# A change to a kernel

A Trainium2 kernel in Tile for eight cores. Each change is traced through the code before it is run; then its result is given, and at the end why.

## The inputs

From the reference program:

~~~python
kernel_name = 'mk_conv_preact_d4_conv_nchw512_r2_dc5b54'
~~~

The reference program's inputs, by name, type and shape, before any split over the cores:

~~~text
x: bfloat16 [32, 256, 28, 28]
L0_conv_gate_w: bfloat16 [8, 256]
L0_conv_gate_b: bfloat16 [8]
L0_conv_expert_w: bfloat16 [8, 256, 256]
L1_conv_dw_w: bfloat16 [256, 1, 3, 3]
L1_conv_dw_b: bfloat16 [256]
L1_conv_bn1_g: bfloat16 [256]
L1_conv_bn1_b: bfloat16 [256]
L1_conv_bn1_m: bfloat16 [256]
L1_conv_bn1_v: bfloat16 [256]
L1_conv_pw_w: bfloat16 [256, 256, 1, 1]
L1_conv_pw_b: bfloat16 [256]
L1_conv_bn2_g: bfloat16 [256]
L1_conv_bn2_b: bfloat16 [256]
L1_conv_bn2_m: bfloat16 [256]
L1_conv_bn2_v: bfloat16 [256]
L2_conv_Wqkv: bfloat16 [256, 768]
L2_conv_bqkv: bfloat16 [768]
L2_conv_Wln: bfloat16 [256, 256]
L2_conv_bln: bfloat16 [256]
~~~

## The kernel

This version passes the check below.

~~~python
import numpy as np
import ml_dtypes
import concourse.tile as tile
from concourse import mybir
BF = mybir.dt.bfloat16
F32 = mybir.dt.float32
AF = mybir.ActivationFunctionType
OP = mybir.AluOpType
AX = mybir.AxisListType
NBIG = 16
NI = 4
HW = 784
P = 128
def input_shard_spec():
    return {"x": (("core_a", "core_b", "hbm"), None, None, None)}
def kernel(tc, ins, outs):
    nc = tc.nc
    V, S, G, T = nc.vector, nc.scalar, nc.gpsimd, nc.tensor
    out = outs[0]
    x = ins["x"]
    ident_np = np.eye(P, dtype=np.float32).astype(ml_dtypes.bfloat16)
    grp = np.zeros((P, P), np.float32)
    for i in range(0, P, 8):
        grp[i:i + 8, i:i + 8] = 1.0 / (8 * HW)
    ident_d = nc.inline_tensor(ident_np, name="c_ident")
    grp_d = nc.inline_tensor(grp, name="c_grp")
    with tc.sbuf_pool(name="cst", bufs=1) as cst, \
         tc.sbuf_pool(name="wk", bufs=2) as wk, \
         tc.sbuf_pool(name="sml", bufs=4) as sml, tc.sbuf_pool(name="rcvp", bufs=1) as rcvp, \
         tc.psum_pool(name="ps", bufs=3) as pp, \
         tc.psum_pool(name="pss", bufs=2) as pps:
        ppt = pps
        xs = []
        for i in range(NI):
            xt = cst.tile([P, 2, HW], BF, name=f"x{i}")
            xs.append(xt)
        def load_x(i, eng):
            eng.dma_start(out=xs[i][:], in_=x[i].rearrange("(k p) h w -> p k (h w)", p=P))
        load_x(0, nc.sync)
        grp_t = cst.tile([P, P], F32, name="grp_t")
        nc.scalar.dma_start(out=grp_t[:], in_=grp_d[:])
        ident = cst.tile([P, P], BF, name="ident")
        nc.scalar.dma_start(out=ident[:], in_=ident_d[:])
        gw = cst.tile([8, 256], BF, name="gw")
        nc.scalar.dma_start(out=gw[:], in_=ins["L0_conv_gate_w"][:, :])
        gbr = cst.tile([1, 8], BF, name="gbr")
        nc.scalar.dma_start(out=gbr[:], in_=ins["L0_conv_gate_b"][:].rearrange("(o k) -> o k", o=1))
        ew = cst.tile([P, 8, 2, 256], BF, name="ew")
        ewr = ins["L0_conv_expert_w"][:, :, :].rearrange("k (c p) i -> p k c i", p=P)
        for c in range(2):
            nc.sync.dma_start(out=ew[:, 4 * c:4 * c + 4], in_=ewr[:, 4 * c:4 * c + 4])
        load_x(1, nc.sync)
        dww = cst.tile([P, 2, 9], BF, name="dww")
        nc.gpsimd.dma_start(out=dww[:], in_=ins["L1_conv_dw_w"][:, :, :, :].rearrange("(k p) a b c -> p k (a b c)", p=P))
        pvn = ["L1_conv_dw_b", "L1_conv_bn1_g", "L1_conv_bn1_b", "L1_conv_bn1_m", "L1_conv_bn1_v",
               "L1_conv_pw_b", "L1_conv_bn2_g", "L1_conv_bn2_b", "L1_conv_bn2_m", "L1_conv_bn2_v", "L2_conv_bln"]
        pvb = cst.tile([P, len(pvn) + 3, 2], BF, name="pvb")
        for j, n in enumerate(pvn):
            nc.gpsimd.dma_start(out=pvb[:, j, :], in_=ins[n][:].rearrange("(k p) -> p k", p=P))
        nj = len(pvn)
        nc.gpsimd.dma_start(out=pvb[:, nj:nj + 3, :], in_=ins["L2_conv_bqkv"][:].rearrange("(j k p) -> p j k", p=P, k=2))
        pww = cst.tile([P, 2, 256], BF, name="pww")
        nc.sync.dma_start(out=pww[:], in_=ins["L1_conv_pw_w"][:, :, :, :].rearrange("(c p) i a b -> p c (i a b)", p=P))
        wqkv = cst.tile([P, 2, 768], BF, name="wqkv")
        nc.sync.dma_start(out=wqkv[:], in_=ins["L2_conv_Wqkv"][:, :].rearrange("(c p) o -> p c o", p=P))
        wln = cst.tile([P, 2, 256], BF, name="wln")
        nc.sync.dma_start(out=wln[:], in_=ins["L2_conv_Wln"][:, :].rearrange("(c p) o -> p c o", p=P))
        bkr = cst.tile([1, 256], BF, name="bkr")
        nc.sync.dma_start(out=bkr[:], in_=ins["L2_conv_bqkv"][256:512].rearrange("(o k) -> o k", o=1))
        load_x(2, nc.sync)
        load_x(3, nc.sync)
        ones_f = cst.tile([P, P], F32, name="ones_f")
        V.memset(ones_f[:], 1.0)
        ones_b = cst.tile([P, P], BF, name="ones_b")
        V.memset(ones_b[:], 1.0)
        eps_t = cst.tile([P, 1], F32, name="eps_t")
        V.memset(eps_t[:], 1e-5)
        zer = cst.tile([P, 64], BF, name="zer")
        V.memset(zer[:], 0.0)
        ks_t = cst.tile([P, 8], F32, name="ks_t")
        for j in range(8):
            V.memset(ks_t[:, j:j + 1], float(j + 1))
        def ps2(rows=P):
            t = pp.tile([P, 2, 512], F32, name="mm", tag="mm")
            return t
        def psm(shape):
            t = pps.tile([P, 512], F32, name="sm", tag="sm")
            return t[:shape[0], :shape[1]]
        def st(shape, name, dt=F32):
            return sml.tile(shape, dt, name=name)
        def gn(stats):
            ps = psm([P, 4])
            T.matmul(ps, lhsT=grp_t[:], rhs=stats[:], start=True, stop=True)
            mv = st([P, 4], "mv")
            V.tensor_copy(mv[:], ps)
            var = st([P, 2], "var")
            V.tensor_tensor(var[:], mv[:, 0:2], mv[:, 0:2], OP.mult)
            V.tensor_tensor(var[:], mv[:, 2:4], var[:], OP.subtract)
            sd = st([P, 2], "sd")
            S.activation(sd[:], var[:], AF.Sqrt, bias=eps_t[:])
            a = st([P, 2], "a")
            V.reciprocal(a[:], sd[:])
            b = st([P, 2], "b")
            V.scalar_tensor_tensor(b[:], mv[:, 0:2], -1.0, a[:], OP.mult, OP.mult)
            return a, b, mv
        def interior(t, k):
            return t[:, k, 1:29, 2:30]
        def int4(t, k):
            return t[:, k, 1:29, 2:30].rearrange("p (u r) c -> p u r c", u=2)
        def pshalf4(ps):
            return ps[:, :, 0:392].rearrange("p u (r c) -> p u r c", c=28)
        def split2(t):
            v = t[:, 0:514]
            import copy
            ap = v[:, 0:256].rearrange("p (c n) -> p c n", c=2)
            return strided(ap, 386)
        def strided(ap, step):
            l = [list(d) for d in ap.ap]
            l[1][0] = step
            return type(ap)(tensor=ap.tensor, offset=ap.offset, ap=l)
        def border(t, m):
            for k in range(2):
                G.tensor_scalar(t[:, k, 0:30:29, 1:31], zer[:, 0:60].rearrange("p (a b) -> p a b", a=2), m[:, k:k + 1], None, OP.add)
                G.tensor_scalar(t[:, k, 1:29, 1:31:29], zer[:, 0:56].rearrange("p (a b) -> p a b", b=2), m[:, k:k + 1], None, OP.add)
        def junkt():
            return wk.tile([P, HW], BF, name="junk", bufs=2)
        def big(name, shape):
            n = int(np.prod(shape[1:]))
            t = wk.tile([P, 1920], BF, name=name, tag="big", bufs=NBIG)
            v = t[:shape[0], 0:n]
            if len(shape) == 3:
                return v.rearrange("p (a b) -> p a b", a=shape[1])
            return v.rearrange("p (a b c) -> p a b c", a=shape[1], b=shape[2])
        gwT = cst.tile([P, 2, 8], F32, name="gwT")
        gbf = cst.tile([1, 8], F32, name="gbf")
        def setup0():
            for c in range(2):
                pt = pps.tile([P, 512], BF, name="smb", tag="sm")
                T.transpose(pt[:, 0:8], gw[:, c * P:(c + 1) * P], ident[0:8, 0:8])
                V.tensor_copy(gwT[:, c, :], pt[:, 0:8])
            V.tensor_copy(gbf[:], gbr[:])
        def stage0(i, env):
            xt = xs[i]
            stt = st([P, 4], "stats0")
            bst = st([P, 2, 2, 6], "bst")
            bag = st([P, 2, 2], "bag")
            for k in range(2):
                for u in range(2):
                    V.bn_stats(bst[:, k, u, :], xt[:, k, u * 392:(u + 1) * 392])
                V.bn_aggr(bag[:, k, :], bst[:, k, :, :])
            V.tensor_scalar(stt[:, 0:2], bag[:, :, 0], float(HW), None, OP.mult)
            V.tensor_tensor(stt[:, 2:4], bag[:, :, 0], bag[:, :, 0], OP.mult)
            V.tensor_tensor(stt[:, 2:4], stt[:, 2:4], bag[:, :, 1], OP.add)
            V.tensor_scalar(stt[:, 2:4], stt[:, 2:4], float(HW), None, OP.mult)
            a, b, mv = gn(stt)
            pl = st([P, 2], "pl")
            V.tensor_tensor(pl[:], stt[:, 0:2], a[:], OP.mult)
            V.scalar_tensor_tensor(pl[:], pl[:], 1.0 / HW, b[:], OP.mult, OP.add)
            plb = wk.tile([P, 2, P], F32, name="plb")
            for k in range(2):
                V.tensor_scalar(plb[:, k, :], ones_f[:], pl[:, k:k + 1], None, OP.mult)
            pz = psm([P, 8])
            T.matmul(pz, lhsT=plb[:, 0, :], rhs=gwT[:, 0, :], start=True, stop=False)
            T.matmul(pz, lhsT=plb[:, 1, :], rhs=gwT[:, 1, :], start=False, stop=False)
            T.matmul(pz, lhsT=ones_f[0:1, :], rhs=gbf[0:1, :], start=False, stop=True)
            z = st([P, 8], "z")
            V.tensor_copy(z[:], pz)
            zs = st([P, 8], "zs")
            V.max(zs[:], z[:])
            cum = st([P, 8], "cum")
            V.tensor_tensor_scan(cum[:], ones_f[:, 0:8], zs[:], 0.0, OP.mult, OP.add)
            kz = st([P, 8], "kz")
            V.tensor_tensor(kz[:], zs[:], ks_t[:], OP.mult)
            sup = st([P, 8], "sup")
            nk = st([P, 1], "nk")
            V.scalar_tensor_tensor(sup[:], kz[:], 1.0, cum[:], OP.add, OP.is_gt, accum_out=nk[:])
            sz = st([P, 8], "sz")
            ck = st([P, 1], "ck")
            V.tensor_tensor_reduce(sz[:], sup[:], zs[:], 1.0, 0.0, OP.mult, OP.add, accum_out=ck[:])
            rn = st([P, 1], "rn")
            V.reciprocal(rn[:], nk[:])
            tau = st([P, 1], "tau")
            V.tensor_scalar(tau[:], ck[:], -1.0, rn[:], OP.add, OP.mult)
            g = st([P, 8], "g")
            V.tensor_scalar(g[:], z[:], tau[:], 0.0, OP.subtract, OP.max)
            gI = wk.tile([P, 8, P], BF, name="gI")
            for j in range(8):
                V.tensor_scalar(gI[:, j, :], ident[:], g[:, j:j + 1], None, OP.mult)
            pw_ = ps2()
            weT = wk.tile([P, 2, 256], BF, name="weT")
            for ic in range(2):
                for oc in range(2):
                    for j in range(8):
                        T.matmul(pw_[:, ic, oc * P:(oc + 1) * P], lhsT=ew[:, j, oc, ic * P:(ic + 1) * P],
                                 rhs=gI[:, j, :], start=(j == 0), stop=(j == 7))
                S.activation(weT[:, ic, :], pw_[:, ic, 0:256], AF.Identity, scale=a[:, ic:ic + 1])
            yield
            nm = st([P, 2], "nm", BF)
            V.tensor_scalar(nm[:], mv[:, 0:2], -1.0, None, OP.mult)
            pb = psm([P, 2])
            for oc in range(2):
                for ic in range(2):
                    T.matmul(pb[:, oc:oc + 1], lhsT=weT[:, ic, oc * P:(oc + 1) * P], rhs=nm[:, ic:ic + 1],
                             start=(ic == 0), stop=(ic == 1))
            bias = st([P, 2], "bias0")
            V.tensor_copy(bias[:], pb)
            x1p = env["x1p"] = big("x1p", [P, 2, 30, 32])
            st1 = st([P, 4], "stats1")
            for oc in range(2):
                ps = ps2()
                for ic in range(2):
                    for u in range(2):
                        T.matmul(ps[:, u, 0:392], lhsT=weT[:, ic, oc * P:(oc + 1) * P],
                                 rhs=xt[:, ic, u * 392:(u + 1) * 392], start=(ic == 0), stop=(ic == 1))
                V.scalar_tensor_tensor(int4(x1p, oc), pshalf4(ps), bias[:, oc:oc + 1],
                                       xt[:, oc, :].rearrange("p (u r c) -> p u r c", u=2, c=28),
                                       OP.add, OP.add, accum_out=st1[:, oc:oc + 1])
                S.activation(junkt()[:].rearrange("p (r c) -> p r c", c=28), interior(x1p, oc), AF.Square,
                             accum_out=st1[:, 2 + oc:3 + oc])
            env["st1"] = st1
            yield
        dwD = cst.tile([P, 18, P], BF, name="dwD")
        pwT = cst.tile([P, 2, 256], BF, name="pwT")
        pv = cst.tile([P, nj + 3, 2], F32, name="pv")
        cc = cst.tile([P, 8, 2], F32, name="cc")
        DWT = float(np.nextafter(np.float32(4.0), np.float32(0)))
        PWT = float(np.nextafter(np.float32(0.001), np.float32(0)))
        def setup1():
            dwf = cst.tile([P, 2, 9], F32, name="dwf")
            V.tensor_copy(dwf[:], dww[:])
            for k in range(2):
                for t in range(9):
                    V.tensor_scalar(dwD[:, k * 9 + t, :], ident[:], dwf[:, k, t:t + 1], None, OP.mult)
            for ic in range(2):
                pt = pps.tile([P, 512], BF, name="smb", tag="sm")
                for oc in range(2):
                    T.transpose(pt[:, oc * P:(oc + 1) * P], pww[:, oc, ic * P:(ic + 1) * P], ident[:])
                V.tensor_copy(pwT[:, ic, :], pt[:, 0:256])
            V.tensor_copy(pv[:], pvb[:])
            dwb, g1, b1, m1, v1, pwb, g2, b2, m2, v2 = [pv[:, j, :] for j in range(10)]
            sd = cst.tile([P, 2, 2], F32, name="sd12")
            S.activation(sd[:, 0, :], v1, AF.Sqrt, bias=eps_t[:])
            S.activation(sd[:, 1, :], v2, AF.Sqrt, bias=eps_t[:])
            V.reciprocal(sd[:], sd[:])
            V.tensor_tensor(cc[:, 0, :], sd[:, 0, :], g1, OP.mult)
            V.tensor_tensor(cc[:, 3, :], sd[:, 1, :], g2, OP.mult)
            sm_ = cst.tile([P, 2], F32, name="dwsum")
            V.tensor_reduce(sm_[:], dwf[:], AX.X, OP.add)
            V.tensor_tensor(cc[:, 1, :], cc[:, 0, :], sm_[:], OP.mult)
            V.tensor_tensor(cc[:, 2, :], dwb, m1, OP.subtract)
            V.tensor_tensor(cc[:, 2, :], cc[:, 2, :], cc[:, 0, :], OP.mult)
            V.tensor_tensor(cc[:, 2, :], cc[:, 2, :], b1, OP.add)
            V.tensor_tensor(cc[:, 4, :], pwb, m2, OP.subtract)
            V.tensor_tensor(cc[:, 4, :], cc[:, 4, :], cc[:, 3, :], OP.mult)
            V.tensor_tensor(cc[:, 4, :], cc[:, 4, :], b2, OP.add)
            V.tensor_scalar(cc[:, 5, :], cc[:, 4, :], -PWT, None, OP.add)
        def stage1(i, env):
            st1 = env["st1"]
            x1p = env["x1p"]
            a, b, mv = gn(st1)
            border(x1p, mv)
            s1 = st([P, 2], "s1")
            V.tensor_tensor(s1[:], a[:], cc[:, 0, :], OP.mult)
            bb = st([P, 2], "bb")
            V.tensor_tensor(bb[:], b[:], cc[:, 1, :], OP.mult)
            V.tensor_tensor(bb[:], bb[:], cc[:, 2, :], OP.add)
            bt = st([P, 2], "bt")
            V.tensor_scalar(bt[:], bb[:], -DWT, None, OP.add)
            h = big("h", [P, 2, HW])
            ind = st([P, 2], "ind")
            for k in range(2):
                ps = ps2()
                for t in range(9):
                    dy, dx = t // 3, t % 3
                    for u in range(2):
                        T.matmul(ps[:, u, 0:392], lhsT=dwD[:, k * 9 + t, :],
                                 rhs=x1p[:, k, 14 * u + dy:14 * u + dy + 14, 1 + dx:29 + dx],
                                 start=(t == 0), stop=(t == 8))
                S.activation(junkt()[:].rearrange("p (u n) -> p u n", u=2), ps[:, :, 0:392], AF.Relu,
                             bias=bt[:, k:k + 1], scale=s1[:, k:k + 1], accum_out=ind[:, k:k + 1])
                S.activation(h[:, k, :].rearrange("p (u n) -> p u n", u=2), ps[:, :, 0:392], AF.Relu,
                             bias=bb[:, k:k + 1], scale=s1[:, k:k + 1])
            yield
            msk = st([P, 2], "msk")
            V.tensor_scalar(msk[:], ind[:], 0.0, None, OP.is_gt)
            pwm = wk.tile([P, 2, 256], BF, name="pwm")
            for k in range(2):
                V.tensor_scalar(pwm[:, k, :], pwT[:, k, :], msk[:, k:k + 1], None, OP.mult)
            ind2 = st([P, 2], "ind2")
            msk2 = st([P, 2], "msk2")
            r = big("r", [P, 2, HW])
            x2 = big("x2", [P, 2, HW])
            st2 = st([P, 4], "stats2")
            for oc in range(2):
                ps = ps2()
                for k in range(2):
                    for u in range(2):
                        T.matmul(ps[:, u, 0:392], lhsT=pwm[:, k, oc * P:(oc + 1) * P],
                                 rhs=h[:, k, u * 392:(u + 1) * 392], start=(k == 0), stop=(k == 1))
                S.activation(junkt()[:].rearrange("p (u n) -> p u n", u=2), ps[:, :, 0:392], AF.Relu,
                             bias=cc[:, 5, oc:oc + 1], scale=cc[:, 3, oc:oc + 1], accum_out=ind2[:, oc:oc + 1])
                S.activation(r[:, oc, :].rearrange("p (u n) -> p u n", u=2), ps[:, :, 0:392], AF.Relu,
                             bias=cc[:, 4, oc:oc + 1], scale=cc[:, 3, oc:oc + 1])
                V.tensor_scalar(msk2[:, oc:oc + 1], ind2[:, oc:oc + 1], 0.0, None, OP.is_gt)
                V.scalar_tensor_tensor(x2[:, oc, :].rearrange("p (r c) -> p r c", c=28),
                                       r[:, oc, :].rearrange("p (r c) -> p r c", c=28), msk2[:, oc:oc + 1],
                                       interior(x1p, oc), OP.mult, OP.add, accum_out=st2[:, oc:oc + 1])
                S.activation(junkt()[:], x2[:, oc, :], AF.Square, accum_out=st2[:, 2 + oc:3 + oc])
            env["x2"], env["st2"] = x2, st2
            yield
        wq = cst.tile([P, 2, 256], BF, name="wq")
        wkv = cst.tile([P, 2, 512], BF, name="wkv")
        wvT = cst.tile([P, 2, 256], BF, name="wvT")
        bqc = cst.tile([P, 2], F32, name="bqc")
        bkc = cst.tile([1, 256], BF, name="bkc")
        bvl = cst.tile([P, 256], F32, name="bvl")
        bout = cst.tile([P, 2], F32, name="bout")
        def setup2():
            rs = cst.tile([P, 2, 2], F32, name="rs")
            V.tensor_reduce(rs[:], wqkv[:, :, 0:512].rearrange("p c (j o) -> p c j o", j=2), AX.X, OP.add)
            V.tensor_scalar(rs[:], rs[:], 1.0 / 256, None, OP.mult)
            for c in range(2):
                V.tensor_scalar(wq[:, c, :], wqkv[:, c, 0:256], rs[:, c, 0:1], None, OP.subtract)
                V.tensor_scalar(wkv[:, c, 0:128], wqkv[:, c, 384:512], rs[:, c, 1:2], None, OP.subtract)
                V.tensor_scalar(wkv[:, c, 128:256], wqkv[:, c, 256:384], rs[:, c, 1:2], None, OP.subtract)
            for d in range(2):
                pt = pps.tile([P, 512], BF, name="smb", tag="sm")
                for c in range(2):
                    T.transpose(pt[:, c * P:(c + 1) * P], wqkv[:, c, 512 + d * P:512 + (d + 1) * P], ident[:])
                V.tensor_copy(wvT[:, d, :], pt[:, 0:256])
            for c in range(2):
                ps = psm([P, 256])
                for d in range(2):
                    T.matmul(ps, lhsT=wvT[:, d, c * P:(c + 1) * P], rhs=wln[:, d, :], start=(d == 0), stop=(d == 1))
                V.tensor_copy(wkv[:, c, 256:512], ps)
            bvb = cst.tile([P, 2, P], BF, name="bvb")
            for d in range(2):
                V.tensor_scalar(bvb[:, d, :], ones_b[:], pv[:, nj + 2, d:d + 1], None, OP.mult)
            ps = psm([P, 256])
            for d in range(2):
                T.matmul(ps, lhsT=bvb[:, d, :], rhs=wln[:, d, :], start=(d == 0), stop=(d == 1))
            V.tensor_copy(bvl[:], ps)
            ps = psm([P, 2])
            for e in range(2):
                for d in range(2):
                    T.matmul(ps[:, e:e + 1], lhsT=wln[:, d, e * P:(e + 1) * P], rhs=pvb[:, nj + 2, d:d + 1],
                             start=(d == 0), stop=(d == 1))
            V.tensor_tensor(bout[:], ps, pv[:, 10, :], OP.add)
            ps = psm([P, 2])
            T.matmul(ps, lhsT=ones_f[:], rhs=pv[:, nj, :], start=True, stop=True)
            bm = cst.tile([P, 3], F32, name="bm")
            V.tensor_reduce(bm[:, 0:1], ps, AX.X, OP.add)
            V.tensor_scalar(bm[:, 0:1], bm[:, 0:1], -1.0 / 256, None, OP.mult)
            V.tensor_scalar(bqc[:], pv[:, nj, :], bm[:, 0:1], None, OP.add)
            V.tensor_reduce(bm[0:1, 1:2], bkr[:], AX.X, OP.add)
            V.tensor_scalar(bm[0:1, 1:2], bm[0:1, 1:2], -1.0 / 256, None, OP.mult)
            V.tensor_scalar(bkc[0:1, 0:128], bkr[0:1, 128:256], bm[0:1, 1:2], None, OP.add)
            V.tensor_scalar(bkc[0:1, 128:256], bkr[0:1, 0:128], bm[0:1, 1:2], None, OP.add)
        def stage2(i, env):
            x2, st2 = env["x2"], env["st2"]
            a, b, mv = gn(st2)
            xn = big("xn", [P, 2, HW])
            for k in range(2):
                V.tensor_scalar(xn[:, k, :], x2[:, k, :], a[:, k:k + 1], b[:, k:k + 1], OP.mult, OP.add)
            kvr = wk.tile([112, 7, 514], BF, name="kvr")
            G.memset(kvr[:, :, 384:386], 1.0)
            k2 = big("k2", [112, 7, 256])
            k2s = st([112, 8], "k2s")
            for t in range(7):
                ps = ppt.tile([112, 512], F32, name="tk", tag="sm")
                T.matmul(ps[:], lhsT=xn[:, 0, t * 112:(t + 1) * 112], rhs=wkv[:, 0, :], start=True, stop=False)
                T.matmul(ps[:, 0:256], lhsT=ones_b[0:1, 0:112], rhs=bkc[0:1, :], start=False, stop=False,
                         skip_group_check=True)
                T.matmul(ps[:], lhsT=xn[:, 1, t * 112:(t + 1) * 112], rhs=wkv[:, 1, :], start=False, stop=True)
                S.activation(k2[:, t, :], ps[:, 0:256], AF.Square, accum_out=k2s[:, t:t + 1])
                V.tensor_copy(kvr[:, t, 128:384], ps[:, 256:512])
            rk = st([112, 8], "rk")
            V.tensor_scalar(rk[:, 0:7], k2s[:, 0:7], 1e-7, None, OP.add)
            V.reciprocal(rk[:, 0:7], rk[:, 0:7])
            for t in range(7):
                V.tensor_scalar(split2(kvr[:, t, :]), k2[:, t, :].rearrange("p (c n) -> p c n", c=2),
                                rk[:, t:t + 1], None, OP.mult)
            q2 = big("q2", [P, 2, HW])
            q4 = big("q4", [P, 2, HW])
            for c in range(2):
                ps = ps2()
                for ci in range(2):
                    for u in range(2):
                        T.matmul(ps[:, u, 0:392], lhsT=wq[:, ci, c * P:(c + 1) * P],
                                 rhs=xn[:, ci, u * 392:(u + 1) * 392], start=(ci == 0), stop=(ci == 1))
                S.activation(q2[:, c, :].rearrange("p (u n) -> p u n", u=2), ps[:, :, 0:392], AF.Square,
                             bias=bqc[:, c:c + 1])
                V.tensor_tensor(q4[:, c, :], q2[:, c, :], q2[:, c, :], OP.mult)
            pq = psm([112, 8])
            for t in range(7):
                for c in range(2):
                    T.matmul(pq[:, t:t + 1], lhsT=q4[:, c, t * 112:(t + 1) * 112], rhs=ones_b[:, 0:1],
                             start=(c == 0), stop=(c == 1))
            sq = st([112, 8], "sq")
            S.activation(sq[:, 0:7], pq[:, 0:7], AF.Sqrt)
            V.tensor_scalar(sq[:, 0:7], sq[:, 0:7], 1e-19, None, OP.max)
            V.reciprocal(sq[:, 0:7], sq[:, 0:7])
            rqb = wk.tile([112, 7, P], BF, name="rqb")
            for t in range(7):
                V.tensor_scalar(rqb[:, t, :], ones_b[0:112, :], sq[:, t:t + 1], None, OP.mult)
            ps = ps2()
            for t in range(7):
                T.matmul(ps[:, t // 4, (t % 4) * 112:(t % 4 + 1) * 112], lhsT=rqb[:, t, :], rhs=ident[0:112, 0:112],
                         start=True, stop=True)
            rq = wk.tile([P, HW], BF, name="rq")
            S.activation(rq[:, 0:448], ps[:, 0, 0:448], AF.Identity)
            S.activation(rq[:, 448:784], ps[:, 1, 0:336], AF.Identity)
            for c in range(2):
                V.tensor_tensor(q2[:, c, :], q2[:, c, :], rq[:], OP.mult)
            yield
            ps = ps2()
            for t in range(7):
                T.matmul(ps[:, 0, 0:386], lhsT=kvr[:, t, 386:514], rhs=kvr[:, t, 128:514], start=(t == 0), stop=(t == 6))
                T.matmul(ps[:, 1, 0:385], lhsT=kvr[:, t, 0:128], rhs=kvr[:, t, 0:385], start=(t == 0), stop=(t == 6))
            offs = [(258, 0, 256), (0, 128, 384)]
            nsq = st([P, 2], "nsq")
            kvf = wk.tile([P, 2, 256], F32, name="kvf")
            kvw = wk.tile([P, 2, 256], BF, name="kvw")
            csum = st([P, 2], "csum")
            jk2 = wk.tile([P, P], F32, name="jk2")
            for c in range(2):
                d0, v0, s0 = offs[c]
                V.tensor_tensor_reduce(jk2[:], ps[:, c, d0:d0 + P], ident[:], 1.0, 0.0, OP.mult, OP.add,
                                       accum_out=nsq[:, c:c + 1])
                V.tensor_copy(csum[:, c:c + 1], ps[:, c, s0:s0 + 1])
                V.scalar_tensor_tensor(kvf[:, c, :], bvl[:], csum[:, c:c + 1], ps[:, c, v0:v0 + 256], OP.mult, OP.add)
            cn = st([P, 2], "cn")
            S.activation(cn[:], nsq[:], AF.Sqrt)
            V.tensor_scalar(cn[:], cn[:], 1e-12, 28.0, OP.max, OP.mult)
            V.reciprocal(cn[:], cn[:])
            for c in range(2):
                V.tensor_scalar(kvw[:, c, :], kvf[:, c, :], cn[:, c:c + 1], None, OP.mult)
            x3p = env["x3p"] = big("x3p", [P, 2, 30, 32])
            st3 = st([P, 4], "stats3")
            for e in range(2):
                ps = ps2()
                for c in range(2):
                    for u in range(2):
                        T.matmul(ps[:, u, 0:392], lhsT=wkv[:, c, 256 + e * P:256 + (e + 1) * P],
                                 rhs=xn[:, c, u * 392:(u + 1) * 392], start=(c == 0), stop=False)
                for c in range(2):
                    for u in range(2):
                        T.matmul(ps[:, u, 0:392], lhsT=kvw[:, c, e * P:(e + 1) * P],
                                 rhs=q2[:, c, u * 392:(u + 1) * 392], start=False, stop=(c == 1))
                V.scalar_tensor_tensor(int4(x3p, e), pshalf4(ps), bout[:, e:e + 1],
                                       x2[:, e, :].rearrange("p (u r c) -> p u r c", u=2, c=28),
                                       OP.add, OP.add, accum_out=st3[:, e:e + 1])
                S.activation(junkt()[:].rearrange("p (r c) -> p r c", c=28), interior(x3p, e), AF.Square,
                             accum_out=st3[:, 2 + e:3 + e])
            env["st3"] = st3
            yield
        og = cst.tile([P, NI, 2, HW], BF, name="og")
        def stage3(i, env):
            st3 = env["st3"]
            x3p = env["x3p"]
            a, b, mv = gn(st3)
            border(x3p, mv)
            a9 = st([P, 2], "a9")
            V.tensor_scalar(a9[:], a[:], 1.0 / 9, None, OP.mult)
            vs = big("vs", [P, 2, 28, 32])
            for k in range(2):
                E = V if i == NI - 1 else G
                E.tensor_tensor(vs[:, k, :, 1:31], x3p[:, k, 0:28, 1:31], x3p[:, k, 1:29, 1:31], OP.add)
                E.tensor_tensor(vs[:, k, :, 1:31], vs[:, k, :, 1:31], x3p[:, k, 2:30, 1:31], OP.add)
                ps = ps2()
                for dx in range(3):
                    for u in range(2):
                        T.matmul(ps[:, u, 0:392], lhsT=ident[:], rhs=vs[:, k, 14 * u:14 * u + 14, 1 + dx:29 + dx],
                                 start=(dx == 0), stop=(dx == 2))
                tmp = wk.tile([P, HW], BF, name="tmpo")
                S.activation(tmp[:].rearrange("p (u n) -> p u n", u=2), ps[:, :, 0:392], AF.Identity,
                             bias=b[:, k:k + 1], scale=a9[:, k:k + 1])
                V.tensor_tensor(og[:, i, k, :].rearrange("p (r c) -> p r c", c=28),
                                tmp[:].rearrange("p (r c) -> p r c", c=28), interior(x3p, k), OP.add)
        def send(i):
            rcv = rcvp.tile([P, 8, 2 * HW], BF, name="rcv")
            with tc.collective(replica_groups=[list(range(8))], shared_outs=[rcv[:]], sems=1) as ccx:
                (sem,) = ccx.sems
                inc = ccx.remote_dma_broadcast_einops(rcv[:], og[:, i].rearrange("p k n -> p (k n)"), remote_sem=sem, repeat="R p f -> S p R f")
                ccx.wait_inc(sem, inc, acquire=[rcv[:]])
            ov = out[:, :, :, :].rearrange("(r i) (k p) h w -> i r p k (h w)", i=NI, p=P)
            for r in range(8):
                nc.sync.dma_start(out=ov[i, r], in_=rcv[:, r].rearrange("p (k n) -> p k n", k=2))
        def image(i):
            env = {}
            if i == 0:
                setup0()
            yield from stage0(i, env)
            if i == 0:
                setup1()
            yield from stage1(i, env)
            if i == 0:
                setup2()
            yield from stage2(i, env)
            stage3(i, env)
            send(i)
            yield
        gens = [image(i) for i in range(NI)]
        LAG = 2
        step = 0
        live = set(range(NI))
        while live:
            for i in range(NI):
                if i in live and step >= LAG * i:
                    try:
                        next(gens[i])
                    except StopIteration:
                        live.discard(i)
            step += 1
~~~

## The check

Each version is built for the chip and then run in the instruction-level simulator with its race detector on. The run must end, and the outputs must be finite and agree with the reference within bounds. A version can fail by a data race, a semaphore race, a deadlock, NaN or inf, wrong values, a read of memory that it has not written, or a refusal by the build. The simulator fills memory that was never written with NaN and refuses most reads of bytes that still belong to an earlier tile. Tile gives a tile its slot at its first write; tiles of one tag take their slots in the order in which the code first writes them, while other ready work may be reordered; a deadlock over slots is found when the kernel is built.

## Change 1, to the kernel above

~~~diff
--- before.py
+++ after.py
@@ -501,7 +501,7 @@
             send(i)
             yield
         gens = [image(i) for i in range(NI)]
-        LAG = 2
+        LAG = 1
         step = 0
         live = set(range(NI))
         while live:
~~~

### Trace

1. The diff has one hunk: `LAG = 2` becomes `LAG = 1`. It alters only when `step >= LAG * i` first admits image i. No shape, index, bank or semaphore line is edited. What moves is the order in which the four generators' segments are emitted, and with it the first-write order and lifetimes of tags `big`, `weT`, `kvr`, `mv`, `ind`, `stats0..3`, `mm`, `sm` and `rcv`.

2. The segments, counted by `yield`, are: A (stage0 up to `weT`), B (x1p, st1), C (stage1 depthwise, h), D (r, x2), E (stage2 up to the scaled q2), F (x3p), G (stage3 and send). The new order is s0 A0; s1 B0 A1; s2 C0 B1 A2; s3 D0 C1 B2 A3; s4 E0 D1 C2 B3; s5 F0 E1 D2 C3; s6 G0 F1 E2 D3; s7 G1 F2 E3; s8 G2 F3; s9 G3.

3. Does any image read a setup product before image 0 wrote it? `setup0()` precedes A0, and A1 comes at s1. `setup1()` heads C0 at s2, and C1 comes at s3. `setup2()` heads E0 at s4, and E1 comes at s5. `if i == 0` stands before each matching stage, so `gwT`, `dwD`, `pwT`, `cc`, `wq`, `wkv`, `bvl` and `bout` are all emitted ahead of their readers. The four `load_x` calls precede every generator.

4. Do the `big` tiles fit in `NBIG = 16`? Lifetimes are x1p B to D, h C to D, r D, x2 D to F, xn and q2 E to F, k2 and q4 E, x3p F to G, vs G. At s3, D0 holds x1p0, h0, r0, x2_0, x1p1: 5. At s4, E0 adds four to x2_0, x1p1, h1, x1p2: 8; after D1, C2, B3 there remain x2_0, xn0, q2_0, x2_1, x1p2, h2, x1p3: 7. At s5, F0 takes x3p0 (8) and frees x2_0, xn0, q2_0, leaving 5; E1 rises to 9, leaves 7; D2 rises to 9, leaves 6; h3 makes 7. At s6, vs0 makes 8, then x3p0 and vs0 leave 5 with x1p3, h3 included among x2_1, xn1, q2_1, x2_2.

5. The last count needs correcting: the names at s6 after G0 are x2_1, xn1, q2_1, x2_2, x1p3, h3, which is 6. F1 makes 7 and leaves x3p1, x2_2, x1p3, h3: 4. E2 peaks at 8 and leaves 6; D3 peaks at 8. Steps s7 to s9 only shrink. The peak is 9 of 16.

6. Would strict rotation of slots break? After x1p3 the `big` first writes are x3p0, xn1, k2_1, q2_1, q4_1, r2, x2_2, h3, vs0, x3p1, xn2, k2_2, q2_2, q4_2, r3, x2_3. So x2_3 is sixteenth, and its write reads `interior(x1p, oc)` of x1p3. A fixed modulo-16 slot would therefore wait on itself. Tile's slots, however, are allocated from a free pool of released tiles; by then x3p0, k2_1 and many others are released, so x2_3 finds a slot. The other pairs are nearer, x1p2 to x2_2 being 15.

7. Can reordering across tags make a cycle? First writes per tag stay in code order, so the earliest unissued instruction competes only with tiles that precede it in code. Its tag's count is then at most the program-order count, 9 here.

8. The two-slot `wk` tags: `weT` crosses A to B, but B0 precedes A1 and B1 precedes A2, so one is live. `kvr` crosses E to F, and F0 precedes E1: one live. `pwm`, `rqb`, `rq`, `kvf`, `kvw` and `tmpo` stay inside a segment.

9. The four-slot `sml` tags: `mv` from A3 (s3) is read by `nm` in B3 (s4), with gn calls of E0 and C2 between: distance 2 of 4. `st1`, `st2`, `st3` and `ind` are each consumed in the next step, before the next image writes its own.

10. PSUM: `mm` takes 3 × 2 banks and `sm` 2 × 1, together the 8 banks in the Trainium skill's PSUM page. No PSUM tile crosses a `yield`; every group's `start` to `stop` stays in its own tile, so no open group shares a bank with another image.

11. `rcv` has one buffer. Sends are emitted G0, G1, G2, G3, the same sequence on all eight cores, now one step apart. Each has its own `tc.collective` with `wait_inc(..., acquire=[rcv[:]])`, and the store DMAs read the tile before the next first write takes its slot. The handshake inside the collective is not printed, but nothing in it depends on `LAG`. `og[:, i]` is separate per image.

12. Values: every image runs the same operations on the same operands, including `E = V if i == NI - 1`. The forecast is a pass. The riskiest access is the write of x2_3 while x1p3 is still read, closed by `bufs=NBIG` with at most 9 live tiles; a small doubt remains over slot choice and over the closer sends.

Verdict before the run: it passes the check (chance of passing: 87 in 100).

### Result

The version passed the check.

## Why change 1 passed

A near version deadlocked:

~~~text
concourse.bass_interp.DeadlockException: Deadlock detected!
Tile kvr_1485 (needed by I-1486, InstMemset from kernel.py::366) is waiting for a slot of tag 'kvr' (without tag= or offset=, a tile's tag is its name) of pool 'wk' (bufs=2); all of that tag's slots are held by kvr_1229, kvr_1357.
Tile tk_1501 (needed by I-1502, InstMatmult from kernel.py::371) is waiting for a slot of tag 'sm' of pool 'pss' (bufs=2); all of that tag's slots are held by tk_1489, tk_1495.
If the tiles on a line above must be live at the same time, raise bufs= for their tag or give some of them another tag.
[cut]
~~~

From that version to this one:

~~~diff
--- before.py
+++ after.py
@@ -502,5 +502,5 @@
             yield
         gens = [image(i) for i in range(NI)]
-        LAG = 0
+        LAG = 1
         step = 0
         live = set(range(NI))
~~~

The tag that the near version ran out of is `kvr` in pool `wk`, with `bufs=2`. Its first write is `G.memset(kvr[:, :, 384:386], 1.0)`, before stage 2's first `yield`. Its last readers are the matmuls right after that `yield`. The inner loop visits images in rising order, so a step emits the second half of stage 2 for image i-1 before the first half for image i. One `kvr` is therefore live in emission order.

`LAG = 0` admits all four images at step 0, so four first halves precede any second half. The message shows this: `kvr_1485` waits while `kvr_1229` and `kvr_1357` hold both slots, likely image 2 behind images 0 and 1. Image 2's `tk_1489` and `tk_1495` likely cannot drain, because `V.tensor_copy(kvr[:, t, 128:384], ps[:, 256:512])` needs the missing `kvr`, so `tk_1501` waits too. Image 2's `pq` then gets no `sm` slot, and its `rqb` and the `mm` tile written from it never start. The `mm` tile that image 0 needs to read its `kvr` is first written later in code, so it waits behind that one.

The deciding rule, stated with the check, is that tiles of one tag are first written in code order.

The trace in hindsight. The forecast was right. Step 8 decided it: "F0 precedes E1: one live" is what the near version loses. The last count of step 4, which gives 5 live `big` tiles after G0, is false; step 5 corrects it to 6. A recount agrees with these figures: seven segments; `big` peaks at 9 in s5 (x3p0, x2_1, x1p2, h2, x1p3 and E1's four); x2_3 is the sixteenth first write after x1p3, x2_2 the fifteenth after x1p2; `mv` of A3 has two later gn calls before its read; PSUM uses 6 + 2 banks. Step 12 names `big` as riskiest, though the near run failed on `kvr`. Step 11 rested on the unprinted handshake; the pass settles it only for the simulator. A chip was not run.

To carry over. When the start offset between interleaved generators changes, list each tile that lives across a `yield` and check that, in code order, no first write of its tag finds all `bufs` slots held by tiles whose last reader comes later.
